# Attention stage: residual add spread over ScalarE, GpSimd and VectorE, with a retimed output schedule and a stage switch

A Trainium2 kernel in raw Bass, reviewed for correctness before it was run.

## The reference

~~~python
import numpy as np
import jax
import jax.numpy as jnp
def _softmax(x, axis=-1):
    return jax.nn.softmax(x, axis=axis)
def _gelu(x):
    return jax.nn.gelu(x, approximate=True)
def _silu(x):
    return jax.nn.silu(x)
def _sigmoid(x):
    return jax.nn.sigmoid(x)
def _layernorm(x, axis=-1, eps=1e-05):
    m = jnp.mean(x, axis=axis, keepdims=True)
    v = jnp.var(x, axis=axis, keepdims=True)
    return (x - m) / jnp.sqrt(v + eps)
def _scatter_add(tgt, idx, src, axis=0):
    return tgt.at[idx].add(src)
def _segment_sum(src, seg, n):
    return jax.ops.segment_sum(src, seg, n)
kernel_name = 'mk_xattn_ffn_d2_seqx_r4_07a3d7'
def setup_inputs(seed: int=0):
    np.random.seed(seed)
    _w = jnp.asarray
    def _rec_inputs():
        import jax
        import jax.numpy as jnp
        _rk = jax.random.key(seed)
        x = 7.22e-05 + 1 * jax.random.normal(jax.random.fold_in(_rk, 1), (4, 1024, 256), jnp.float32)
        _lenS = 1024 - jax.random.randint(jax.random.fold_in(_rk, 7), (4,), 0, max(1, 1024 // 4) + 1, jnp.int32)
        _lenS2 = 154 - jax.random.randint(jax.random.fold_in(_rk, 8), (4,), 0, max(1, 154 // 4) + 1, jnp.int32)
        _ctx_1024P = jax.random.normal(jax.random.fold_in(_rk, 11), (4, 16, 256), jnp.float32)
        _ctx_1024c = jax.random.dirichlet(jax.random.fold_in(_rk, 511), 0.3 * jnp.ones((16,), jnp.float32), (4, 154))
        _ctx_1024t = jnp.einsum('bsk,bkd->bsd', _ctx_1024c, _ctx_1024P)
        _ctx_1024t = _ctx_1024t * jax.lax.rsqrt(jnp.mean(jnp.square(_ctx_1024t)) + 1e-12) * 0.953939
        ctx_1024 = 4.13588e-05 + 0.999923 * (_ctx_1024t + 0.3 * jax.random.normal(jax.random.fold_in(_rk, 611), (4, 154, 256), jnp.float32))
        _validS = jnp.arange(1024)[None, :] < _lenS[:, None]
        _validS2 = jnp.arange(154)[None, :] < _lenS2[:, None]
        _causal = jnp.tril(jnp.ones((1024, 1024), dtype=bool))
        mask_BxSxS2_ik1 = jnp.where(jnp.broadcast_to(_validS2[:, None, :], (4, 1024, 154)), 1, 0).astype(jnp.int32)
        mask_Bx1xSxS2_ff0 = jnp.where(jnp.ones((4, 1, 1024, 154), dtype=bool), 0.0, -1000000000.0).astype(jnp.float32)
        return (x, ctx_1024, mask_BxSxS2_ik1, mask_Bx1xSxS2_ff0)
    x, ctx_1024, mask_BxSxS2_ik1, mask_Bx1xSxS2_ff0 = _rec_inputs()
    def _L0_xattn_setup():
        import jax, jax.numpy as jnp
        import numpy as np
        D_MODEL = 256
        N_HEADS = 16
        D_K = D_MODEL // N_HEADS
        NEG_INF = -1e+30
        key = jax.random.key(seed)
        ks = jax.random.split(key, 12)
        B, S = (4, 512)
        scale = 1.0 / np.sqrt(D_MODEL)
        inp = {'query': jax.random.normal(ks[0], (B, S, D_MODEL), jnp.float32), 'key': jax.random.normal(ks[1], (B, S, D_MODEL), jnp.float32), 'value': jax.random.normal(ks[2], (B, S, D_MODEL), jnp.float32), 'mask': jax.random.randint(ks[3], (B, S, S), 0, 2, jnp.int32), 'w_q': jax.random.normal(ks[4], (D_MODEL, D_MODEL), jnp.float32) * scale, 'b_q': jnp.zeros((D_MODEL,), jnp.float32), 'w_k': jax.random.normal(ks[5], (D_MODEL, D_MODEL), jnp.float32) * scale, 'b_k': jnp.zeros((D_MODEL,), jnp.float32), 'w_v': jax.random.normal(ks[6], (D_MODEL, D_MODEL), jnp.float32) * scale, 'b_v': jnp.zeros((D_MODEL,), jnp.float32), 'w_o': jax.random.normal(ks[7], (D_MODEL, D_MODEL), jnp.float32) * scale, 'b_o': jnp.zeros((D_MODEL,), jnp.float32)}
        return inp
    _L0_xattn_all = _L0_xattn_setup()
    _L0_xattn_in = {k: v for k, v in _L0_xattn_all.items() if k in ('w_q', 'b_q', 'w_k', 'b_k', 'w_v', 'b_v', 'w_o', 'b_o')}
    del _L0_xattn_all
    def _L0_ffn_setup():
        import jax, jax.numpy as jnp
        import numpy as np
        B, S, D, F, E, K = (2, 512, 256, 512, 8, 2)
        key = jax.random.key(seed)
        ks = jax.random.split(key, 5)
        scale = 0.02
        return {'x': jax.random.normal(ks[0], (B, S, D), dtype=jnp.float32), 'Wg': jax.random.normal(ks[1], (E, D), dtype=jnp.float32) * scale, 'W1': jax.random.normal(ks[2], (E, F, D), dtype=jnp.float32) * scale, 'W2': jax.random.normal(ks[3], (E, F, D), dtype=jnp.float32) * scale, 'W3': jax.random.normal(ks[4], (E, D, F), dtype=jnp.float32) * scale}
    _L0_ffn_all = _L0_ffn_setup()
    _L0_ffn_in = {k: v for k, v in _L0_ffn_all.items() if k in ('Wg', 'W1', 'W2', 'W3')}
    del _L0_ffn_all
    def _L1_xattn_setup():
        import jax, jax.numpy as jnp
        import numpy as np
        HIDDEN = 256
        HEADS = 16
        N, T1, T2 = (2, 512, 512)
        def _split_heads(x):
            n, t, e = x.shape
            return x.reshape(n, t, HEADS, e // HEADS).transpose(0, 2, 1, 3)
        key = jax.random.key(seed)
        k1, k2, k3, k4 = jax.random.split(key, 4)
        q = jax.random.normal(k1, (N, T1, HIDDEN), dtype=jnp.float32)
        encoder_k = jax.random.normal(k2, (N, T2, HIDDEN), dtype=jnp.float32)
        encoder_v = jax.random.normal(k3, (N, T2, HIDDEN), dtype=jnp.float32)
        encoder_attention_mask = jnp.zeros((N, 1, T2, T2), dtype=jnp.float32)
        wo_w = jax.random.normal(k4, (HIDDEN, HIDDEN), dtype=jnp.float32) * (1.0 / np.sqrt(HIDDEN))
        wo_b = jnp.zeros((HIDDEN,), dtype=jnp.float32)
        return {'q': q, 'encoder_k': encoder_k, 'encoder_v': encoder_v, 'encoder_attention_mask': encoder_attention_mask, 'wo_w': wo_w, 'wo_b': wo_b}
    _L1_xattn_all = _L1_xattn_setup()
    _L1_xattn_in = {k: v for k, v in _L1_xattn_all.items() if k in ('wo_w', 'wo_b')}
    del _L1_xattn_all
    def _L1_ffn_setup():
        import jax, jax.numpy as jnp
        import numpy as np
        BLOCK = 16
        _GRID = jnp.array([0.0, 0.5, 1.0, 1.5, 2.0, 3.0, 4.0, 6.0], dtype=jnp.float32)
        _MID = jnp.array([0.25, 0.75, 1.25, 1.75, 2.5, 3.5, 5.0], dtype=jnp.float32)
        def fp4_quant_dequant(x):
            shape = x.shape
            xb = x.reshape(shape[:-1] + (shape[-1] // BLOCK, BLOCK))
            scale = jnp.max(jnp.abs(xb), axis=-1, keepdims=True) / 6.0
            scale = jnp.maximum(scale, jnp.float32(1e-12))
            xn = xb / scale
            idx = jnp.searchsorted(_MID, jnp.abs(xn))
            q = _GRID[idx] * jnp.sign(xn) * scale
            return q.reshape(shape)
        def fp4_linear(x, w):
            xq = fp4_quant_dequant(x)
            wq = fp4_quant_dequant(w)
            return jnp.einsum('bsk,nk->bsn', xq, wq)
        key = jax.random.key(seed)
        k1, k2, k3, k4 = jax.random.split(key, 4)
        H, I = (256, 704)
        x = jax.random.normal(k1, (4, 1024, H), dtype=jnp.float32)
        w_gate = jax.random.normal(k2, (I, H), dtype=jnp.float32) * 0.02
        w_up = jax.random.normal(k3, (I, H), dtype=jnp.float32) * 0.02
        w_down = jax.random.normal(k4, (H, I), dtype=jnp.float32) * 0.02
        return {'x': x, 'w_gate': w_gate, 'w_up': w_up, 'w_down': w_down}
    _L1_ffn_all = _L1_ffn_setup()
    _L1_ffn_in = {k: v for k, v in _L1_ffn_all.items() if k in ('w_gate', 'w_up', 'w_down')}
    del _L1_ffn_all
    return {'x': x, 'ctx_1024': ctx_1024, 'mask_BxSxS2_ik1': mask_BxSxS2_ik1, 'mask_Bx1xSxS2_ff0': mask_Bx1xSxS2_ff0, 'L0_xattn_w_q': _L0_xattn_in['w_q'], 'L0_xattn_b_q': _L0_xattn_in['b_q'], 'L0_xattn_w_k': _L0_xattn_in['w_k'], 'L0_xattn_b_k': _L0_xattn_in['b_k'], 'L0_xattn_w_v': _L0_xattn_in['w_v'], 'L0_xattn_b_v': _L0_xattn_in['b_v'], 'L0_xattn_w_o': _L0_xattn_in['w_o'], 'L0_xattn_b_o': _L0_xattn_in['b_o'], 'L0_ffn_Wg': _L0_ffn_in['Wg'], 'L0_ffn_W1': _L0_ffn_in['W1'], 'L0_ffn_W2': _L0_ffn_in['W2'], 'L0_ffn_W3': _L0_ffn_in['W3'], 'L1_xattn_wo_w': _L1_xattn_in['wo_w'], 'L1_xattn_wo_b': _L1_xattn_in['wo_b'], 'L1_ffn_w_gate': _L1_ffn_in['w_gate'], 'L1_ffn_w_up': _L1_ffn_in['w_up'], 'L1_ffn_w_down': _L1_ffn_in['w_down']}
def reference(x, ctx_1024, mask_BxSxS2_ik1, mask_Bx1xSxS2_ff0, L0_xattn_w_q, L0_xattn_b_q, L0_xattn_w_k, L0_xattn_b_k, L0_xattn_w_v, L0_xattn_b_v, L0_xattn_w_o, L0_xattn_b_o, L0_ffn_Wg, L0_ffn_W1, L0_ffn_W2, L0_ffn_W3, L1_xattn_wo_w, L1_xattn_wo_b, L1_ffn_w_gate, L1_ffn_w_up, L1_ffn_w_down):
    import jax
    import jax.numpy as jnp
    def _L0_xattn_ref(query, key, value, mask, w_q, b_q, w_k, b_k, w_v, b_v, w_o, b_o):
        import jax, jax.numpy as jnp
        import numpy as np
        D_MODEL = 256
        N_HEADS = 16
        D_K = D_MODEL // N_HEADS
        NEG_INF = -1e+30
        B, Sq, _ = query.shape
        Sk = key.shape[1]
        Q = (query @ w_q.T + b_q).reshape(B, Sq, N_HEADS, D_K).transpose(0, 2, 1, 3)
        K = (key @ w_k.T + b_k).reshape(B, Sk, N_HEADS, D_K).transpose(0, 2, 1, 3)
        V = (value @ w_v.T + b_v).reshape(B, Sk, N_HEADS, D_K).transpose(0, 2, 1, 3)
        scores = jnp.einsum('bhqd,bhkd->bhqk', Q, K) / jnp.sqrt(jnp.float32(D_K))
        scores = jnp.where(mask[:, None, :, :] == 0, NEG_INF, scores)
        attn = jax.nn.softmax(scores, axis=-1)
        context = jnp.einsum('bhqk,bhkd->bhqd', attn, V)
        context = context.transpose(0, 2, 1, 3).reshape(B, Sq, D_MODEL)
        return context @ w_o.T + b_o
    def _L0_ffn_ref(x, Wg, W1, W2, W3):
        import jax, jax.numpy as jnp
        import numpy as np
        B, S, D, F, E, K = (2, 512, 256, 512, 8, 2)
        k = K
        scores = jnp.einsum('bsd,ed->bse', x, Wg)
        topk_scores, topk_idx = jax.lax.top_k(scores, k)
        topk_probs = jax.nn.softmax(topk_scores, axis=-1)
        h1 = jnp.einsum('bsd,efd->bsef', x, W1)
        h2 = jnp.einsum('bsd,efd->bsef', x, W2)
        hidden = jax.nn.silu(h1) * h2
        expert_out = jnp.einsum('bsef,edf->bsed', hidden, W3)
        onehot = jax.nn.one_hot(topk_idx, scores.shape[-1], dtype=x.dtype)
        gating = jnp.einsum('bsk,bske->bse', topk_probs, onehot)
        return jnp.einsum('bse,bsed->bsd', gating, expert_out)
    def _L1_xattn_ref(q, encoder_k, encoder_v, encoder_attention_mask, wo_w, wo_b):
        import jax, jax.numpy as jnp
        import numpy as np
        HIDDEN = 256
        HEADS = 16
        N, T1, T2 = (2, 512, 512)
        def _split_heads(x):
            n, t, e = x.shape
            return x.reshape(n, t, HEADS, e // HEADS).transpose(0, 2, 1, 3)
        qh = _split_heads(q)
        kh = _split_heads(encoder_k)
        vh = _split_heads(encoder_v)
        scores = jnp.einsum('bhqd,bhkd->bhqk', qh, kh) + encoder_attention_mask
        weights = jax.nn.softmax(scores, axis=-1)
        ctx = jnp.einsum('bhqk,bhkd->bhqd', weights, vh)
        ctx = ctx.transpose(0, 2, 1, 3).reshape(q.shape[0], q.shape[1], -1)
        return jax.nn.relu(ctx @ wo_w.T + wo_b)
    def _L1_ffn_ref(x, w_gate, w_up, w_down):
        import jax, jax.numpy as jnp
        import numpy as np
        BLOCK = 16
        _GRID = jnp.array([0.0, 0.5, 1.0, 1.5, 2.0, 3.0, 4.0, 6.0], dtype=jnp.float32)
        _MID = jnp.array([0.25, 0.75, 1.25, 1.75, 2.5, 3.5, 5.0], dtype=jnp.float32)
        def fp4_quant_dequant(x):
            shape = x.shape
            xb = x.reshape(shape[:-1] + (shape[-1] // BLOCK, BLOCK))
            scale = jnp.max(jnp.abs(xb), axis=-1, keepdims=True) / 6.0
            scale = jnp.maximum(scale, jnp.float32(1e-12))
            xn = xb / scale
            idx = jnp.searchsorted(_MID, jnp.abs(xn))
            q = _GRID[idx] * jnp.sign(xn) * scale
            return q.reshape(shape)
        def fp4_linear(x, w):
            xq = fp4_quant_dequant(x)
            wq = fp4_quant_dequant(w)
            return jnp.einsum('bsk,nk->bsn', xq, wq)
        gate = fp4_linear(x, w_gate)
        y = fp4_linear(x, w_up)
        h = jax.nn.silu(gate) * y
        return fp4_linear(h, w_down)
    x = x + _L0_xattn_ref(_layernorm(x, axis=-1), ctx_1024, ctx_1024, mask_BxSxS2_ik1, L0_xattn_w_q, L0_xattn_b_q, L0_xattn_w_k, L0_xattn_b_k, L0_xattn_w_v, L0_xattn_b_v, L0_xattn_w_o, L0_xattn_b_o)
    x = x + _L0_ffn_ref(_layernorm(x, axis=-1), L0_ffn_Wg, L0_ffn_W1, L0_ffn_W2, L0_ffn_W3)
    x = x + _L1_xattn_ref(_layernorm(x, axis=-1), ctx_1024, ctx_1024, mask_Bx1xSxS2_ff0, L1_xattn_wo_w, L1_xattn_wo_b)
    x = x + _L1_ffn_ref(_layernorm(x, axis=-1), L1_ffn_w_gate, L1_ffn_w_up, L1_ffn_w_down)
    return x
_drawn_inputs = setup_inputs
def setup_inputs(seed=0):
    import zlib
    import numpy as np
    out = dict(_drawn_inputs(seed))
    spreads = {'L0_xattn_b_q': (0.0, 0.364),
     'L0_xattn_b_k': (0.0, 0.8),
     'L0_xattn_b_v': (0.0, 0.1),
     'L0_xattn_b_o': (0.0, 0.1),
     'L1_xattn_wo_b': (0.0, 0.1)}
    factors = {'L0_ffn_Wg': 4.02,
     'L0_ffn_W1': 3.501,
     'L0_ffn_W2': 3.454,
     'L0_ffn_W3': 3.461,
     'L1_ffn_w_gate': 2.733}
    for name, (base, spread) in spreads.items():
        noise = np.random.default_rng([zlib.crc32(name.encode()), seed]).standard_normal(out[name].shape)
        drawn = base * np.exp(spread * noise) if base else spread * noise
        out[name] = jnp.asarray(drawn.astype(out[name].dtype))
    for name, factor in factors.items():
        out[name] = (out[name] * factor).astype(out[name].dtype)
    return out
~~~

## The kernel before

This version passed the check below.

Parts that the change does not touch are left out, as marked.

~~~python
from contextlib import ExitStack, contextmanager
import numpy as np
import concourse.bass as bass
from concourse import mybir
F32, F32R, BF16, I32, U32 = (mybir.dt.float32, mybir.dt.float32r, mybir.dt.bfloat16, mybir.dt.int32,
                             mybir.dt.uint32)
ALU = mybir.AluOpType
ACT = mybir.ActivationFunctionType
AX = mybir.AxisListType
P = 128
LOG_P = 7
B, S, D = 4, 1024, 256
SK = 154
H, DK = 16, 16
TOK = B * S
NT = TOK // P
BLK = 512
NB = TOK // BLK
TPB = BLK // P
KC = D // P
KM, KR = P, SK - P
CTX = B * SK
PAIRS = [(0, 0), (0, 1), (1, 0), (1, 1), (0, 2), (2, 0)]
ROWS = DK * len(PAIRS)
NEG = -1e30
EPS = 1e-5
HPU = 3
UNITS1 = [(u, t) for u in range(-(-H // HPU)) for t in range(TPB)]
NG = 4
# ... lines 30 to 74 left out
def stage_semaphores(nc, prefix):
    used = []
    def sem(name):
        used.append(nc.alloc_semaphore(name=prefix + name))
# ... lines 79 to 105 left out
def normalise_block(e, X, xn, rstd, shift, n, k, xn_ready):
    for t in range(TPB):
        T = n * TPB + t
# ... lines 109 to 115 left out
def prepare_keys(nc, X, stats, fw, x, ctxT, wkT, bk, wvT, bv, key_parts, v_dram):
    with ExitStack() as ctx:
        def sb(name, shape, dt=F32):
            return ctx.enter_context(nc.sbuf_tensor("pk_" + name, shape, dt))
# ... lines 120 to 127 left out
        ps = ctx.enter_context(nc.psum_tensor("pk_ps", [P, 8, BLK], F32))
# ... lines 129 to 135 left out
        def _(e):
            e.memset(fw[:], 0.0).then_inc(fw_zeroed, 1)
            e.wait_ge(fw_zeroed, 1)
        @block.sync
        def _(e):
            e.dma_start(cT[:], ctxT.rearrange("(c p) t -> p c t", p=P)).then_inc(w_loaded, 16)
            e.dma_start(wk[:], wkT.rearrange("(c p) t -> p c t", p=P)).then_inc(w_loaded, 16)
            e.dma_start(wv[:], wvT.rearrange("(c p) t -> p c t", p=P)).then_inc(w_loaded, 16)
            e.dma_start(bks[:], bk).then_inc(w_loaded, 16)
            e.dma_start(bvs[:], bv.partition_broadcast(P)).then_inc(w_loaded, 16)
            for q in range(4):
                e.dma_start(X[:, q * 8:q * 8 + 8, :], x[q * 8:q * 8 + 8].rearrange("n p d -> p n d")
                            ).then_inc(x_loaded[q], 16)
            for l, steps in ((1, 4), (0, 8)):
                e.wait_ge(cut, steps)
                for i in range(3):
                    e.dma_start(key_parts[l, i].rearrange("(c p) t -> p c t", p=P), parts[l][:, i, :, :]
# ... lines 153 to 159 left out
        def _(e):
            e.wait_ge(w_loaded, 80)
            for m in range(KC):
                for a in range(2):
# ... lines 164 to 176 left out
        def _(e):
            e.wait_ge(w_loaded, 80)
            def split(src, p, n):
                e.tensor_copy(p[:, 0], src).then_inc(cut, 1)
# ... lines 181 to 187 left out
            def quarter_stats(q):
                e.wait_ge(x_loaded[q], 16)
                with e.Fori(0, NT // 16) as i:
                    for t in range(4):
                        tile_stats(e, X, stats, q * (NT // 4) + 4 * i + t).then_inc(x_stats, 1)
            split(cT[:], parts[1], 0)
            quarter_stats(0)
            for m in range(KC):
                for a in range(2):
                    e.wait_ge(k_ready, 2 * m + a + 1)
                    e.tensor_scalar(kf[:, m, a * half:(a + 1) * half], ps[:, 2 * m + a, 0:half],
                                    bks[:, m:m + 1], DK ** -0.5, ALU.add, ALU.mult).then_inc(k_taken, 1)
            e.wait_ge(k_taken, 4)
            split(kf[:], parts[0], 4)
# ... lines 202 to 208 left out
            quarter_stats(3)
            e.wait_ge(x_stats, NT)
def prepare_queries(nc, X, stats, ident, query_parts, wqT=None, bq=None):
    tag = "q0_" if wqT is not None else "q1_"
    with ExitStack() as ctx:
        def sb(name, shape, dt=F32):
            return ctx.enter_context(nc.sbuf_tensor(tag + name, shape, dt))
# ... lines 216 to 221 left out
        tp = ctx.enter_context(nc.psum_tensor(tag + "tp", [P, 2, KC, BLK], F32))
        qp = ctx.enter_context(nc.psum_tensor(tag + "qp", [P, 2, KC, BLK], F32))
# ... lines 224 to 231 left out
        def _(e):
            if project:
                e.dma_start(wq[:], wqT.rearrange("(c p) t -> p c t", p=P)).then_inc(w_loaded, 16)
                e.dma_start(bqs[:], bq).then_inc(w_loaded, 16)
            def body(n, k, i, more):
                e.wait_ge(part2, n + 1)
# ... lines 238 to 240 left out
            for k in range(2):
                e.wait_ge(stored[k], 16 * (NB // 2))
        @block.scalar
        def _(e):
            ln_scalar(e)
            e.wait_ge(norm_ready, 1)
            e.wait_ge(w_loaded if project else zero_bias, 32 if project else 1)
            def body(n, k, i, more):
                if more:
# ... lines 250 to 261 left out
        def _(e):
            def turn(n, k):
                e.wait_ge(xn_ready, TPB * (n + 1))
                if reused(n):
                    e.wait_ge(xnT_ready if project else rest_ready, KC * (n - 1))
                transpose_block(e, tp, xn, ident, k, tp_ready)
            def body(n, k, i, more):
# ... lines 269 to 279 left out
            if project:
                e.wait_ge(w_loaded, 32)
            for k in range(2):
                turn(k, k)
            block_pairs(e, body)
        @block.vector
        def _(e):
# ... lines 287 to 309 left out
            if project:
                e.wait_ge(w_loaded, 32)
            else:
                e.memset(bqs[:], 0.0).then_inc(zero_bias, 1)
# ... lines 314 to 319 left out
def attention(nc, tag, X, stats, ident, ident_b, query_parts, key_parts, v_dram, mask, maskT, woT, bo, exact_mask, relu,
              prefetch=None):
    MDT = F32R if exact_mask else BF16
    NMP = 2 if exact_mask else 1
    with ExitStack() as ctx:
        def sb(name, shape, dt=F32):
            return ctx.enter_context(nc.sbuf_tensor(tag + name, shape, dt))
        def pb(name, shape, dt=F32):
            return ctx.enter_context(nc.psum_tensor(tag + name, shape, dt))
        sem = ctx.enter_context(stage_semaphores(nc, tag))
        QS = sb("QS", [P, 2, H, BLK], BF16)
# ... lines 331 to 335 left out
        raw2, raw2r = sb("raw2", [P, 2, BLK], mask.dtype), sb("raw2r", [P, 2, BLK], mask.dtype)
        M1 = raw1 if exact_mask else sb("M1", [P, 2, TPB, SK])
        M2, M2r = sb("M2", [P, NMP, 2, BLK], MDT), sb("M2r", [P, NMP, 2, BLK], MDT)
        identm = sb("identm", [P, P], MDT)
        spread_f, spread = sb("spread_f", [P, P]), sb("spread", [P, P], MDT)
        E = sb("E", [P, 2, 5, BLK])
        CT = sb("CT", [P, 2, NG, BLK])
        rmax = sb("rmax", [P, 2, TPB, H])
        nrest = sb("nrest", [P, 2, 2, TPB, H])
        nparts = sb("nparts", [P, 2, TPB, 3, H], BF16)
        nT = sb("nT", [3 * H, 2, BLK], BF16)
        rsum, cn, cnT = sb("rsum", [P, H]), sb("cn", [P, D]), sb("cnT", [P, KC, P])
        wo, bos, o = sb("wo", [P, KC, D]), sb("bo", [P, D]), sb("o", [P, D])
        S2 = pb("S2", [P, 2, BLK])
        S1 = pb("S1", [P, 2, BLK])
        CX = pb("CX", [P, 2, BLK])
        Y0 = pb("Y0", [P, BLK])
        Y1 = pb("Y1", [P, BLK])
        Y0b = Y0[:].bitcast(BF16)
        w_loaded, v_clear, ones_set, spread_set, k2_ones = (
            sem(s) for s in ("w_loaded", "v_clear", "ones_set", "spread_set", "k2_ones"))
        q_loaded = [[sem(f"q_loaded{k}_{g}") for g in range(NG)] for k in range(2)]
        q_first = [sem(f"q_first{k}") for k in range(2)]
        n_loaded = [sem(f"n_loaded{k}") for k in range(2)]
        raw_loaded = [sem(f"raw_loaded{k}") for k in range(2)]
        k1_loaded, v_loaded, k2_ready, v2_ready, mask1_ready, mask2_high, mask2_ready = (
            sem(s) for s in ("k1_loaded", "v_loaded", "k2_ready", "v2_ready", "mask1_ready", "mask2_high",
                             "mask2_ready"))
        s1_ready, max_done, nparts_step, nT_in_psum, nT_ready = (
            sem(s) for s in ("s1_ready", "max_done", "nparts_step", "nT_in_psum", "nT_ready"))
        s2_ready, exp_done, pv_done, ct_ready = (sem(s) for s in ("s2_ready", "exp_done", "pv_done", "ct_ready"))
        c_ready, rsum_ready, cn_ready, ct2_ready, cnT_ready, o_ready, o_taken, x_ready = (
            sem(s) for s in ("c_ready", "rsum_ready", "cn_ready", "ct2_ready", "cnT_ready", "o_ready", "o_taken",
                             "x_ready"))
        x_stats = sem("x_stats")
        def batches(e, body):
            body(0, True, False)
            with e.Fori(1, B - 1) as b:
                body(b, False, False)
            body(B - 1, False, True)
        OUT_FROM, OUT_EVERY, NT_AT = 4, 4, 15
        OUT_STEPS = {OUT_FROM + OUT_EVERY * t + step: (t, step) for t in range(TPB) for step in range(3)}
        OUT_BEFORE_NT = sum(step == 0 and u < NT_AT for u, (_, step) in OUT_STEPS.items())
        def pass1_units(u):
            return range(min(NU1, -(-NU1 * u // (NT_AT - 1))), min(NU1, -(-NU1 * (u + 1) // (NT_AT - 1))))
        def out_step(u):
            return OUT_STEPS.get(u, (None, None))
        block = ctx.enter_context(nc.Block())
        @block.sync
        def _(e):
            def load_first_queries(n):
                for r, (qi, _) in enumerate(PAIRS):
                    e.dma_start(QS[r * DK:(r + 1) * DK, n, :, :],
# ... lines 389 to 412 left out
            load_first_queries(0)
            e.dma_start(wo[:], woT.rearrange("(c p) t -> p c t", p=P)).then_inc(w_loaded, 16)
            e.dma_start(bos[:], bo.partition_broadcast(P)).then_inc(w_loaded, 16)
            e.wait_ge(v_clear, 5)
            load_values(0)
# ... lines 418 to 425 left out
            if prefetch is not None:
                prefetch(e)
            def body(b, first, last):
                for k in range(2):
                    n = 2 * b + k
                    for g in range(NG):
# ... lines 432 to 439 left out
                        if not last:
                            if g == 0:
                                wait_apart(e, mask2_ready, 2 * (n + 1))
                                e.wait_ge(max_done, NU1 * (n + 1)) if exact_mask else e.wait_ge(mask1_ready, n + 1)
                                load_masks(n + 2, b + 1, k)
                            e.wait_ge(s2_ready, NU2 * n + 5 * (g + 1))
                            load_queries(n + 2, k, g)
            batches(e, body)
        @block.gpsimd
        def _(e):
# ... lines 450 to 452 left out
            e.memset(spread_f[:], 0.0).then_inc(v_clear, 1)
            e.memset(M2r[:], 0.0).then_inc(v_clear, 1) if not exact_mask else e.memset(
                M2r[:].bitcast(F32), 0.0).then_inc(v_clear, 1)
            e.wait_ge(v_clear, 5)
# ... lines 457 to 473 left out
            def convert2(n, b, k):
                wait_apart(e, raw_loaded[k], 48 * (b + 1))
                if not (isinstance(n, int) and n < 2):
                    wait_apart(e, s2_ready, NU2 * (n - 1))
                pairs = ((raw2[:, k, :], M2[:, :, k, :]), (raw2r[0:KR, k, :], M2r[0:KR, :, k, :]))
                for m, (raw, out) in enumerate(pairs):
# ... lines 480 to 486 left out
            def spread_values(b):
                e.wait_ge(v_loaded, 80 * (b + 1))
                if not (isinstance(b, int) and b == 0):
                    wait_apart(e, pv_done, NU2 * 2 * b)
                e.tensor_copy(V2[:, :, 0:DK], Vn[:].rearrange("p (h d) -> p h d", h=H)).then_inc(v2_ready, 1)
                for j in range(4):
                    r = slice(32 * j, 32 * j + 32)
                    wait_apart(e, v2_ready, 5 * b + j + 1)
                    e.tensor_copy(VR[r, :, 32 * j:32 * j + DK],
                                  Vr[r, :].rearrange("p (g j d) -> p j g d", g=NG, j=4)[:, j]
                                  ).then_inc(v2_ready, 1)
                wait_apart(e, v2_ready, 5 * b + 5)
            convert1(0, 0, 0)
            convert2(0, 0, 0)
            spread_values(0)
            convert1(1, 0, 1)
            def body(b, first, last):
                if not first:
                    spread_values(b)
                for k in range(2):
                    n = 2 * b + k
                    if not (last and k == 1):
                        convert2(n + 1, b if k == 0 else b + 1, 1 - k)
                    if not last:
                        convert1(n + 2, b + 1, k)
            batches(e, body)
        @block.tensor
        def _(e):
            e.wait_ge(spread_set, 6)
            e.wait_ge(w_loaded, 32)
            def pass1(n, b, k, v):
                u, t = UNITS1[v]
                heads = range(HPU * u, min(H, HPU * (u + 1)))
                if v == 0:
                    e.wait_ge(k1_loaded, 96 * (b + 1))
                if t == 0:
                    for g in sorted({h // 4 for h in heads}):
                        if isinstance(b, int) and b == 0:
# ... lines 525 to 543 left out
            def scores(n, k, u):
                g, j = UNITS2[u]
                if not (isinstance(n, int) and n == 0 and u < 2):
                    e.wait_ge(exp_done, NU2 * n + u - 1)
                bank = S2[:, u % 2, :]
                m_in, m_w = (M2r, spread) if j < 0 else (M2, identm)
# ... lines 550 to 560 left out
            def values(n, g):
                if not (isinstance(n, int) and n == 0 and g < 2):
                    e.wait_ge(ct_ready, NG * n + g - 1)
                e.wait_ge(exp_done, NU2 * n + 5 * g + 5)
                bank = CX[:, g % 2, :]
                e.matmul(bank, VR[:, g, :], E[:, g % 2, 0, :], start=True, stop=False,
                         skip_group_check=True).then_inc(pv_done, 1)
                for j in range(4):
                    e.matmul(bank[32 * j:32 * j + 32], V2[:, 4 * g + j, :], E[:, g % 2, 1 + j, :], start=False,
                             stop=(j == 3), skip_group_check=True).then_inc(pv_done, 1)
            def out(n, k, t, step, turned):
                T = TPB * n + t
# ... lines 573 to 580 left out
                if step == 1:
                    e.wait_ge(cn_ready, T + 1)
                    if not (isinstance(T, int) and T == 0):
                        e.wait_ge(o_taken, T)
                    for c in range(KC):
                        mm = e.transpose(Y1[:, c * P:(c + 1) * P], cn[:, c * P:(c + 1) * P], ident[:])
                    mm.then_inc(ct2_ready, 1)
                if step == 2:
                    e.wait_ge(cnT_ready, T + 1)
                    for c in range(KC):
                        mm = e.matmul(Y1[:, D:2 * D], cnT[:, c, :], wo[:, c, :], start=(c == 0),
                                      stop=(c == KC - 1))
                    mm.then_inc(o_ready, 1)
            for v in range(NU1):
                pass1(0, 0, 0, v)
            turn_max(0, 0, None)
            def body(b, first, last):
                for k in range(2):
                    n = 2 * b + k
# ... lines 600 to 628 left out
        @block.scalar
        def _(e):
            def evacuate(n, k, g):
                e.wait_ge(pv_done, NU2 * n + 5 * g + 5)
                if not (isinstance(n, int) and n < 2):
                    e.wait_ge(c_ready, TPB * (n - 1))
                e.activation(CT[:, k, g, :], CX[:, g % 2, :], ACT.Copy).then_inc(ct_ready, 1)
            def context_T(T):
                e.wait_ge(ct2_ready, T + 1)
                if not (isinstance(T, int) and T == 0):
                    e.wait_ge(o_ready, T)
                e.activation(cnT[:].rearrange("p c t -> p (c t)"), Y1[:, 0:D], ACT.Copy).then_inc(cnT_ready, 1)
            def turned_block(b, k):
                e.wait_ge(nT_in_psum, 2 * b + k + 1)
                if not (isinstance(b, int) and b == 0):
                    e.wait_ge(n_loaded[k], 48 * b)
                e.activation(nT[:, k, :], Y0b[0:3 * H, 0:BLK], ACT.Copy).then_inc(nT_ready, 1)
            turned_block(0, 0)
            def body(b, first, last):
                for k in range(2):
                    n = 2 * b + k
                    ahead, behind = not (last and k == 1), not (first and k == 0)
                    for u in range(NU2):
                        g, j = UNITS2[u]
                        e.wait_ge(s2_ready, NU2 * n + u + 1)
                        if not (isinstance(n, int) and n == 0 and g < 2):
                            e.wait_ge(pv_done, NU2 * n + 5 * (g - 1) + j - 3)
                        e.activation(E[:, g % 2, j + 1, :], S2[:, u % 2, :], ACT.Exp).then_inc(exp_done, 1)
                        if ahead and u == NT_AT:
                            turned_block(b + k, 1 - k)
                        t, step = out_step(u)
                        if behind and step == 1:
                            context_T(TPB * (n - 1) + t)
                        if u % 5 == 3 and u > 3:
                            evacuate(n, k, u // 5 - 1)
                    evacuate(n, k, NG - 1)
            batches(e, body)
# ... lines 666 to 668 left out
        def _(e):
            def maxima(n, b, k, v):
                u, t = UNITS1[v]
                wait_apart(e, s1_ready, NU1 * n + v + 1)
                if v == 0:
                    wait_apart(e, raw_loaded[k], 48 * (b + 1)) if exact_mask else wait_apart(e, mask1_ready, n + 1)
                    if not (isinstance(n, int) and n < 2):
                        wait_apart(e, nparts_step, 5 * (n - 1))
# ... lines 677 to 682 left out
            def cut_max(n, b, k):
# ... lines 684 to 687 left out
                p = [nparts[:, k, :, i, :] for i in range(3)]
                e.tensor_scalar(p[0], rmax[:, k], -1.0, None, ALU.mult).then_inc(nparts_step, 1)
                e.wait_ge(nparts_step, 5 * n + 1)
                e.scalar_tensor_tensor(out=r[0], in0=rmax[:, k], scalar=-1.0, in1=p[0], op0=ALU.mult,
# ... lines 692 to 698 left out
            def normalise(T):
                e.wait_ge(c_ready, T + 1)
                y = Y0[:].rearrange("p (h w) -> p h w", w=32)
                if not (isinstance(T, int) and T == 0):
                    e.wait_ge(cn_ready, T)
                e.reciprocal(rsum[:], y[:, :, DK]).then_inc(rsum_ready, 1)
                e.wait_ge(rsum_ready, T + 1)
                if not (isinstance(T, int) and T == 0):
                    e.wait_ge(ct2_ready, T)
                e.tensor_tensor(cn[:].rearrange("p (h d) -> p h d", h=H), y[:, :, 0:DK],
                                rsum[:].unsqueeze(2).to_broadcast([P, H, DK]), ALU.mult).then_inc(cn_ready, 1)
            def residual(T):
                e.wait_ge(o_ready, T + 1)
                if not (isinstance(T, int) and T == 0):
                    e.wait_ge(x_ready, T)
                e.tensor_tensor(o[:], Y1[:, D:2 * D], bos[:], ALU.add).then_inc(o_taken, 1)
                e.wait_ge(o_taken, T + 1)
                e.scalar_tensor_tensor(out=X[:, T, :], in0=o[:], scalar=0.0, in1=X[:, T, :],
                                       op0=ALU.max if relu else ALU.add, op1=ALU.add).then_inc(x_ready, 1)
                e.wait_ge(x_ready, T + 1)
                tile_stats(e, X, stats, T).then_inc(x_stats, 1)
            def copy_keys(b):
                e.wait_ge(k1_loaded, 96 * (b + 1))
                if not (isinstance(b, int) and b == 0):
                    e.wait_ge(s2_ready, NU2 * 2 * b)
                e.tensor_copy(K2[0:ROWS].rearrange("p h s -> p (h s)").bitcast(F32),
                              K1[0:ROWS].rearrange("p h s -> p (h s)").bitcast(F32)).then_inc(k2_ready, 1)
            e.memset(K2[ROWS:P, :, :], 1.0).then_inc(k2_ones, 1)
            e.wait_ge(w_loaded, 32)
            copy_keys(0)
            for v in range(NU1):
                maxima(0, 0, 0, v)
            cut_max(0, 0, 0)
            def body(b, first, last):
                if not first:
                    copy_keys(b)
                for k in range(2):
                    n = 2 * b + k
                    ahead, behind = not (last and k == 1), not (first and k == 0)
                    for u in range(NU2):
                        if ahead:
                            for v in pass1_units(u):
                                maxima(n + 1, b + k, 1 - k, v)
                            if u == NT_AT - 2:
                                cut_max(n + 1, b + k, 1 - k)
                        t, step = out_step(u)
                        if behind and step == 0:
                            normalise(TPB * (n - 1) + t)
                        if behind and step == 2:
                            residual(TPB * (n - 1) + t)
            batches(e, body)
            normalise(TPB * (NB - 1))
            for t in range(TPB):
                if t + 1 < TPB:
                    normalise(TPB * (NB - 1) + t + 1)
                residual(TPB * (NB - 1) + t)
            e.wait_ge(x_stats, NT)
FI = 704
FIC = -(-FI // P)
LAST = FI - (FIC - 1) * P
HALF = FI // 2
QB = 16
ROUND = 1.5 * 2.0 ** 22
TIE_DOWN = 1.0 - 2.0 ** -22
EXPONENT = 0x7F800000
def quantiser(sb, name, width):
    blocks = [sb(f"{name}_{s}", [P, width // QB]) for s in ("amax", "scale", "inv")]
    return (*blocks, sb(f"{name}_v", [P, width]), sb(f"{name}_m", [P, width]))
def by_block(ap):
# ... lines 768 to 783 left out
MEASURE_STEPS = 6
# ... lines 785 to 792 left out
GU, DN = 2 * FIC * D, KC * FI
def fp4_weights(fw):
    return (fw[:, 0:GU].rearrange("p (a d) -> p a d", d=D),
            fw[:, GU:GU + DN].rearrange("p (a f) -> p a f", f=FI))
def load_fp4_weights(e, fw, w_gate, w_up, w_down, loaded):
    gu, dn = fp4_weights(fw)
    for s, w in enumerate((w_gate, w_up)):
# ... lines 800 to 804 left out
NE, FE = 8, 512
FC = FE // P
TOP = 2
MB = (TOP * TOK + NE * (P - 1)) // P + 1
assert MB % 2 == 0
WSHARE = -(-(GU + DN) // (MB // 2 - 3) // QB) * QB
FW = WSHARE * (MB // 2 - 3)
def mixture_of_experts(nc, X, stats, ident, xn_dram, acc_dram, wgT, W1, w1_loaded, w2T, w3T, fw, w_gate, w_up, w_down):
    with ExitStack() as outer:
        W2 = outer.enter_context(nc.sbuf_tensor("m_W2", [P, NE, KC, FE], F32))
        W3 = outer.enter_context(nc.sbuf_tensor("m_W3", [P, NE, FC, D], F32))
        best = outer.enter_context(nc.sbuf_tensor("m_best", [P, NT, 8], F32))
        best_i = outer.enter_context(nc.sbuf_tensor("m_best_i", [P, NT, 8], U32))
        row_of = outer.enter_context(nc.sbuf_tensor("m_row_of", [P, MB], U32))
        gate_of = outer.enter_context(nc.sbuf_tensor("m_gate_of", [P, MB], F32))
        expert_of = outer.enter_context(nc.sbuf_tensor("m_expert_of", [P, MB], I32))
# ... lines 821 to 827 left out
def route(nc, X, stats, ident, xn_dram, acc_dram, wgT, w2T, w3T, W2, W3, best, best_i, w_loaded,
              acc_stored):
    with ExitStack() as ctx:
        def sb(name, shape, dt=F32):
            return ctx.enter_context(nc.sbuf_tensor("r_" + name, shape, dt))
# ... lines 833 to 837 left out
        tp = ctx.enter_context(nc.psum_tensor("r_tp", [P, 2, KC, BLK], F32))
        lg = ctx.enter_context(nc.psum_tensor("r_lg", [P, 2, BLK], F32))
# ... lines 840 to 848 left out
        def _(e):
            e.dma_start(wg[:], wgT.rearrange("(c p) t -> p c t", p=P)).then_inc(wg_loaded, 16)
            e.wait_ge(zeroed, 1)
            e.dma_start(acc_dram[TOK:TOK + P, :], zero[:]).then_inc(stored, 16)
            e.dma_start(xn_dram[TOK:TOK + P, :], zero[:]).then_inc(stored, 16)
            def body(n, k, i, more):
                e.wait_ge(xn_ready, TPB * (n + 1))
                e.dma_start(xn_v[:, bass.ts(n, TPB), :], xn[:, k]).then_inc(xn_stored[k], 16)
            block_pairs(e, body)
            for x in range(NE):
                e.dma_start(W2[:, x], w2T[x].rearrange("(c p) f -> p c f", p=P)).then_inc(w_loaded, 16)
                e.dma_start(W3[:, x], w3T[x].rearrange("(c p) f -> p c f", p=P)).then_inc(w_loaded, 16)
            e.dma_start(acc_v, X[:]).then_inc(acc_stored, 16)
            e.wait_ge(stored, 32)
            for k in range(2):
                e.wait_ge(xn_stored[k], 16 * (NB // 2))
        @block.scalar
        def _(e):
# ... lines 867 to 899 left out
        def _(e):
# ... lines 901 to 906 left out
            def body(n, k, i, more):
# ... lines 908 to 910 left out
                for t in range(TPB):
                    e.max(top[:, k, t, :], lg[:, k, t * NE:(t + 1) * NE]).then_inc(best_ready, 1)
                if more:
                    context(n + 2, k)
# ... lines 915 to 918 left out
                e.wait_ge(index_ready, TPB * (n + 1))
                e.tensor_copy(best[:, bass.ts(n, TPB), :], top[:, k]).then_inc(kept, 1)
                e.tensor_copy(best_i[:, bass.ts(n, TPB), :], top_i[:, k]).then_inc(kept, 1)
            e.memset(zero[:], 0.0).then_inc(zeroed, 1)
            ln_vector(e)
            for k in range(2):
                context(k, k)
            block_pairs(e, body)
            e.wait_ge(kept, 2 * NB)
SG = 4
def sort_pairs(nc, ident, best, best_i, row_of, gate_of, expert_of):
    with ExitStack() as ctx:
        def sb(name, shape, dt=F32):
            return ctx.enter_context(nc.sbuf_tensor("s_" + name, shape, dt))
# ... lines 933 to 957 left out
        ps = ctx.enter_context(nc.psum_tensor("s_ps", [P, 3, BLK], F32))
# ... lines 959 to 1081 left out
def experts(nc, X, stats, ident, xn_dram, acc_dram, W1, W2, W3, row_of, gate_of, expert_of, fw,
            w_gate, w_up, w_down, w1_loaded, w_loaded, acc_stored):
    with ExitStack() as ctx:
        def sb(name, shape, dt=F32):
            return ctx.enter_context(nc.sbuf_tensor("e_" + name, shape, dt))
        def pb(name, shape):
            return ctx.enter_context(nc.psum_tensor("e_" + name, shape, F32))
# ... lines 1089 to 1278 left out
def transpose_weights(nc, ident, fw, wgu, wd):
    with ExitStack() as ctx:
        sem = ctx.enter_context(stage_semaphores(nc, "w_"))
        gu, dn = fp4_weights(fw)
        tp = ctx.enter_context(nc.psum_tensor("w_tp", [P, 8, BLK], F32))
# ... lines 1284 to 1314 left out
def fp4_feed_forward(nc, X, stats, ident, fw, y):
    with ExitStack() as ctx:
        def sb(name, shape, dt=F32):
            return ctx.enter_context(nc.sbuf_tensor("f_" + name, shape, dt))
        def pb(name, shape):
            return ctx.enter_context(nc.psum_tensor("f_" + name, shape, F32))
# ... lines 1321 to 1361 left out
        def _(e):
            ln_scalar(e)
            e.wait_ge(norm_ready, 1)
            def normalise(t, k):
                if late(t, 2):
                    e.wait_ge(x_measured, t - 1)
                e.activation(xn[:, k, :], X[:, t, :], ACT.Identity, bias=shift[:, bass.ds(t, 1)],
                             scale=rstd[:, bass.ds(t, 1)]).then_inc(xn_ready, 1)
            def x_T(t, k):
                e.wait_ge(xt_ready, t + 1)
                if late(t, 2):
                    e.wait_ge(gu_ready, 2 * (t - 1))
                e.activation(xqT[:, k, 0].rearrange("p c t -> p (c t)"), xt[:, 0:D], ACT.Copy).then_inc(x_high, 1)
            def silu(t, k):
                e.wait_ge(gu_ready, 2 * t + 1)
# ... lines 1377 to 1380 left out
            def h_T(t, k):
# ... lines 1382 to 1384 left out
                for dst, src in h_pieces(k):
                    e.activation(dst[0], src, ACT.Copy).then_inc(h_high, 1)
            def output(t, k, half):
                e.wait_ge(yp_ready, t + 1)
                if late(t, 2):
                    e.wait_ge(stored[k], 16 * half)
                e.activation(o[:, k, :], yp[:, 0:D], ACT.Copy).then_inc(o_ready, 1)
            def body(e, t, k, half):
                if there(t, 3):
# ... lines 1394 to 1408 left out
        def _(e):
            ln_vector(e)
            def measure(x, h):
# ... lines 1412 to 1424 left out
                for i in range(MEASURE_STEPS):
                    for q, src, chain, measured, t in both:
                        if i > 0:
                            e.wait_ge(chain, (MEASURE_STEPS - 1) * t + i)
                        fp4_measure_step(e, q, src, i).then_inc(chain if i < MEASURE_STEPS - 1 else measured, 1)
            def x_rest(t, k):
                e.wait_ge(x_high, t + 1)
# ... lines 1432 to 1434 left out
            def h_rest(t, k):
                for i, (dst, src) in enumerate(h_pieces(k)):
                    e.wait_ge(h_high, 3 * t + (1 if i == 0 else 3))
                    e.tensor_tensor(dst[1], src, dst[0].bitcast(F32), ALU.subtract).then_inc(h_low, 1)
            def hidden(t, k):
# ... lines 1440 to 1443 left out
                e.tensor_tensor(hid[:].rearrange("p (a f) -> p a f", a=2), up[:, :, 0:HALF],
                                act[:, k, :].rearrange("p (a f) -> p a f", a=2), ALU.mult).then_inc(hid_ready, 1)
            def add(t, k):
                e.wait_ge(h_measured, t + 1)
                fp4_add(e, q_h[k]).then_inc(h_added, 1)
# ... lines 1449 to 1463 left out
        def _(e):
            def finish_x(t, k):
# ... lines 1466 to 1469 left out
                def chain(ins):
                    count[0] = count[0] + 1
                    ins.then_inc(x_step, 1)
                    e.wait_ge(x_step, count[0])
                fp4_scale(e, q_x[k]).then_inc(x_step, 1)
                chain(fp4_add(e, q_x[k]))
                chain(fp4_subtract(e, q_x[k]))
# ... lines 1477 to 1494 left out
        def _(e):
# ... lines 1496 to 1523 left out
            def down(t, k):
                e.wait_ge(h_low, 3 * (t + 1))
                if late(t, 1):
                    e.wait_ge(o_ready, t)
                for c in range(FIC):
                    n = P if c < FIC - 1 else LAST
# ... lines 1530 to 1546 left out
        def _(e):
            def body(e, t, k, half):
                if there(t, -2):
                    e.wait_ge(o_ready, t - 1)
                    e.dma_start(y[t - 2], o[:, k, :]).then_inc(stored[k], 16)
            steps(body)(e)
            for k in range(2):
                e.wait_ge(stored[k], 16 * (NT // 2))
def xattn_ffn_kernel(nc, a, out):
    with ExitStack() as ctx:
        X = ctx.enter_context(nc.sbuf_tensor("X", [P, NT, D], F32))
        stats = ctx.enter_context(nc.sbuf_tensor("stats", [P, NT, 6], F32))
        ident = ctx.enter_context(nc.sbuf_tensor("ident", [P, P], F32))
        ident_b = ctx.enter_context(nc.sbuf_tensor("ident_b", [P, P], BF16))
        def dram(name, shape, dt=F32):
            return nc.dram_tensor(name, shape, dt, kind="Internal").ap()
# ... lines 1563 to 1566 left out
        fw = ctx.enter_context(nc.sbuf_tensor("fw", [P, FW], F32))
        constants(nc, ident, ident_b)
        prepare_keys(nc, X, stats, fw, a["x"].rearrange("b (t p) d -> (b t) p d", p=P), a["ctxT"], a["wkT"], a["bk"],
                     a["wvT"], a["bv"], key_parts, v_dram)
        prepare_queries(nc, X, stats, ident, query_parts, a["wqT"], a["bq"])
        with ExitStack() as layer:
            W1 = layer.enter_context(nc.sbuf_tensor("W1", [P, NE, KC, FE], F32))
            sem = layer.enter_context(stage_semaphores(nc, "w1_"))
            w1_loaded = sem("loaded")
            def load_w1(e):
                for x in range(NE):
                    e.dma_start(W1[:, x], a["w1T"][x].rearrange("(c p) f -> p c f", p=P)).then_inc(w1_loaded, 16)
            attention(nc, "a0_", X, stats, ident, ident_b, query_parts, key_parts[0], v_dram,
                      a["mask0"].rearrange("b (t p) s -> (b t) p s", p=P), a["mask0T"], a["woT"], a["bo"],
                      False, False, load_w1)
            mixture_of_experts(nc, X, stats, ident, xn_dram, acc_dram, a["wgT"], W1, w1_loaded, a["w2T"], a["w3T"],
                               fw, a["w_gate"], a["w_up"], a["w_down"])
        prepare_queries(nc, X, stats, ident, query_parts)
        attention(nc, "a1_", X, stats, ident, ident_b, query_parts, key_parts[1], a["ctx"],
                  a["mask1"].rearrange("b o (t p) s -> (b o t) p s", p=P), a["mask1T"], a["wo1T"], a["bo1"],
                  True, True)
        fp4_feed_forward(nc, X, stats, ident, fw,
                         out.rearrange("b (t p) d -> (b t) p d", p=P))
def kernel(**inputs):
    import numpy as _np
    import concourse.bacc as _bacc
    from concourse import mybir as _mybir
    from concourse.bass_utils import run_bass_kernel_spmd as _run
    def arr(name):
        return _np.asarray(inputs[name])
    laid = {
        "x": arr("x"), "ctx": arr("ctx_1024"), "ctxT": arr("ctx_1024").reshape(CTX, D).T,
        "mask0": arr("mask_BxSxS2_ik1"), "mask0T": arr("mask_BxSxS2_ik1").transpose(0, 2, 1),
        "mask1": arr("mask_Bx1xSxS2_ff0"), "mask1T": arr("mask_Bx1xSxS2_ff0")[:, 0].transpose(0, 2, 1),
        "wqT": arr("L0_xattn_w_q").T, "bq": arr("L0_xattn_b_q").reshape(KC, P).T, "wkT": arr("L0_xattn_w_k").T,
# ... lines 1602 to 1610 left out
    for name, v in laid.items():
        v = _np.ascontiguousarray(v)
        arrays[f"in_{name}"] = v
        args[name] = nc.dram_tensor(f"in_{name}", v.shape, _mybir.dt.from_np(v.dtype), kind="ExternalInput").ap()
    out = nc.dram_tensor("out_x", (B, S, D), _mybir.dt.from_np(_np.dtype("float32")), kind="ExternalOutput").ap()
# ... lines 1616 to 1619 left out
~~~

## The change

The change takes the output-projection tail off VectorE inside the attention loop. ScalarE copies each projected tile out of PSUM into a four-tile buffer. GpSimd adds the bias, applies ReLU where asked and adds the residual for a whole block at once, and VectorE takes the layer-norm statistics one block later. The output steps start one unit earlier and the max transposes two units later, so the first output step of all four tiles of a block precedes the turn. A module constant `STAGES`, set to 4, can cut the kernel short for debugging.

~~~diff
--- before.py
+++ after.py
@@ -344,9 +344,9 @@
         nrest = sb("nrest", [P, 2, 2, TPB, H])
         nparts = sb("nparts", [P, 2, TPB, 3, H], BF16)
         nT = sb("nT", [3 * H, 2, BLK], BF16)
         rsum, cn, cnT = sb("rsum", [P, H]), sb("cn", [P, D]), sb("cnT", [P, KC, P])
-        wo, bos, o = sb("wo", [P, KC, D]), sb("bo", [P, D]), sb("o", [P, D])
+        wo, bos, o = sb("wo", [P, KC, D]), sb("bo", [P, D]), sb("o", [P, TPB, D])
         S2 = pb("S2", [P, 2, BLK])
         S1 = pb("S1", [P, 2, BLK])
         CX = pb("CX", [P, 2, BLK])
         Y0 = pb("Y0", [P, BLK])
@@ -366,15 +366,15 @@
         s2_ready, exp_done, pv_done, ct_ready = (sem(s) for s in ("s2_ready", "exp_done", "pv_done", "ct_ready"))
         c_ready, rsum_ready, cn_ready, ct2_ready, cnT_ready, o_ready, o_taken, x_ready = (
             sem(s) for s in ("c_ready", "rsum_ready", "cn_ready", "ct2_ready", "cnT_ready", "o_ready", "o_taken",
                              "x_ready"))
-        x_stats = sem("x_stats")
+        x_step, x_last, x_stats = sem("x_step"), sem("x_last"), sem("x_stats")
         def batches(e, body):
             body(0, True, False)
             with e.Fori(1, B - 1) as b:
                 body(b, False, False)
             body(B - 1, False, True)
-        OUT_FROM, OUT_EVERY, NT_AT = 4, 4, 15
+        OUT_FROM, OUT_EVERY, NT_AT = 3, 4, 17
         OUT_STEPS = {OUT_FROM + OUT_EVERY * t + step: (t, step) for t in range(TPB) for step in range(3)}
         OUT_BEFORE_NT = sum(step == 0 and u < NT_AT for u, (_, step) in OUT_STEPS.items())
         def pass1_units(u):
             return range(min(NU1, -(-NU1 * u // (NT_AT - 1))), min(NU1, -(-NU1 * (u + 1) // (NT_AT - 1))))
@@ -495,8 +495,20 @@
                     e.tensor_copy(VR[r, :, 32 * j:32 * j + DK],
                                   Vr[r, :].rearrange("p (g j d) -> p j g d", g=NG, j=4)[:, j]
                                   ).then_inc(v2_ready, 1)
                 wait_apart(e, v2_ready, 5 * b + 5)
+            def residuals(n):
+                bias = bos[:].unsqueeze(1).to_broadcast([P, TPB, D])
+                steps = 2 if relu else 1
+                rows = X[:, bass.ts(n - 1, TPB), :]
+                e.wait_ge(w_loaded, 32)
+                e.wait_ge(o_taken, TPB * n)
+                e.tensor_tensor(o[:], o[:], bias, ALU.add).then_inc(x_step, 1)
+                e.wait_ge(x_step, steps * (n - 1) + 1)
+                if relu:
+                    e.tensor_scalar(o[:], o[:], 0.0, None, ALU.max).then_inc(x_step, 1)
+                    e.wait_ge(x_step, steps * n)
+                e.tensor_tensor(rows, o[:], rows, ALU.add).then_inc(x_ready, 1)
             convert1(0, 0, 0)
             convert2(0, 0, 0)
             spread_values(0)
             convert1(1, 0, 1)
@@ -508,8 +520,10 @@
                     if not (last and k == 1):
                         convert2(n + 1, b if k == 0 else b + 1, 1 - k)
                     if not last:
                         convert1(n + 2, b + 1, k)
+                    if not (first and k == 0):
+                        residuals(n)
             batches(e, body)
         @block.tensor
         def _(e):
             e.wait_ge(spread_set, 6)
@@ -637,8 +651,13 @@
                 e.wait_ge(ct2_ready, T + 1)
                 if not (isinstance(T, int) and T == 0):
                     e.wait_ge(o_ready, T)
                 e.activation(cnT[:].rearrange("p c t -> p (c t)"), Y1[:, 0:D], ACT.Copy).then_inc(cnT_ready, 1)
+            def take_out(n, t):
+                e.wait_ge(o_ready, TPB * (n - 1) + t + 1)
+                if t == 0 and not (isinstance(n, int) and n < 2):
+                    e.wait_ge(x_ready, n - 1)
+                e.activation(o[:, t, :], Y1[:, D:2 * D], ACT.Copy).then_inc(o_taken, 1)
             def turned_block(b, k):
                 e.wait_ge(nT_in_psum, 2 * b + k + 1)
                 if not (isinstance(b, int) and b == 0):
                     e.wait_ge(n_loaded[k], 48 * b)
@@ -649,8 +668,11 @@
                     n = 2 * b + k
                     ahead, behind = not (last and k == 1), not (first and k == 0)
                     for u in range(NU2):
                         g, j = UNITS2[u]
+                        t, step = out_step(u - 1)
+                        if behind and step == 2:
+                            take_out(n, t)
                         e.wait_ge(s2_ready, NU2 * n + u + 1)
                         if not (isinstance(n, int) and n == 0 and g < 2):
                             e.wait_ge(pv_done, NU2 * n + 5 * (g - 1) + j - 3)
                         e.activation(E[:, g % 2, j + 1, :], S2[:, u % 2, :], ACT.Exp).then_inc(exp_done, 1)
@@ -708,15 +730,15 @@
                 e.tensor_tensor(cn[:].rearrange("p (h d) -> p h d", h=H), y[:, :, 0:DK],
                                 rsum[:].unsqueeze(2).to_broadcast([P, H, DK]), ALU.mult).then_inc(cn_ready, 1)
             def residual(T):
                 e.wait_ge(o_ready, T + 1)
-                if not (isinstance(T, int) and T == 0):
-                    e.wait_ge(x_ready, T)
-                e.tensor_tensor(o[:], Y1[:, D:2 * D], bos[:], ALU.add).then_inc(o_taken, 1)
+                e.wait_ge(x_ready, NB - 1)
+                t = T % TPB
+                e.tensor_tensor(o[:, t, :], Y1[:, D:2 * D], bos[:], ALU.add).then_inc(o_taken, 1)
                 e.wait_ge(o_taken, T + 1)
-                e.scalar_tensor_tensor(out=X[:, T, :], in0=o[:], scalar=0.0, in1=X[:, T, :],
-                                       op0=ALU.max if relu else ALU.add, op1=ALU.add).then_inc(x_ready, 1)
-                e.wait_ge(x_ready, T + 1)
+                e.scalar_tensor_tensor(out=X[:, T, :], in0=o[:, t, :], scalar=0.0, in1=X[:, T, :],
+                                       op0=ALU.max if relu else ALU.add, op1=ALU.add).then_inc(x_last, 1)
+                e.wait_ge(x_last, t + 1)
                 tile_stats(e, X, stats, T).then_inc(x_stats, 1)
             def copy_keys(b):
                 e.wait_ge(k1_loaded, 96 * (b + 1))
                 if not (isinstance(b, int) and b == 0):
@@ -743,16 +765,18 @@
                                 cut_max(n + 1, b + k, 1 - k)
                         t, step = out_step(u)
                         if behind and step == 0:
                             normalise(TPB * (n - 1) + t)
-                        if behind and step == 2:
-                            residual(TPB * (n - 1) + t)
+                        if u >= NU2 - TPB and not (isinstance(n, int) and n < 2):
+                            e.wait_ge(x_ready, n - 1)
+                            tile_stats(e, X, stats, TPB * (n - 2) + u - (NU2 - TPB)).then_inc(x_stats, 1)
             batches(e, body)
             normalise(TPB * (NB - 1))
             for t in range(TPB):
                 if t + 1 < TPB:
                     normalise(TPB * (NB - 1) + t + 1)
                 residual(TPB * (NB - 1) + t)
+                tile_stats(e, X, stats, TPB * (NB - 2) + t).then_inc(x_stats, 1)
             e.wait_ge(x_stats, NT)
 FI = 704
 FIC = -(-FI // P)
 LAST = FI - (FIC - 1) * P
@@ -1578,16 +1602,26 @@
                     e.dma_start(W1[:, x], a["w1T"][x].rearrange("(c p) f -> p c f", p=P)).then_inc(w1_loaded, 16)
             attention(nc, "a0_", X, stats, ident, ident_b, query_parts, key_parts[0], v_dram,
                       a["mask0"].rearrange("b (t p) s -> (b t) p s", p=P), a["mask0T"], a["woT"], a["bo"],
                       False, False, load_w1)
-            mixture_of_experts(nc, X, stats, ident, xn_dram, acc_dram, a["wgT"], W1, w1_loaded, a["w2T"], a["w3T"],
+            if STAGES >= 2:
+                mixture_of_experts(nc, X, stats, ident, xn_dram, acc_dram, a["wgT"], W1, w1_loaded, a["w2T"], a["w3T"],
                                fw, a["w_gate"], a["w_up"], a["w_down"])
-        prepare_queries(nc, X, stats, ident, query_parts)
-        attention(nc, "a1_", X, stats, ident, ident_b, query_parts, key_parts[1], a["ctx"],
-                  a["mask1"].rearrange("b o (t p) s -> (b o t) p s", p=P), a["mask1T"], a["wo1T"], a["bo1"],
-                  True, True)
-        fp4_feed_forward(nc, X, stats, ident, fw,
-                         out.rearrange("b (t p) d -> (b t) p d", p=P))
+        if STAGES >= 3:
+            prepare_queries(nc, X, stats, ident, query_parts)
+            attention(nc, "a1_", X, stats, ident, ident_b, query_parts, key_parts[1], a["ctx"],
+                      a["mask1"].rearrange("b o (t p) s -> (b o t) p s", p=P),
+                      a["mask1T"], a["wo1T"], a["bo1"], True, True)
+        y = out.rearrange("b (t p) d -> (b t) p d", p=P)
+        if STAGES >= 4:
+            fp4_feed_forward(nc, X, stats, ident, fw, y)
+        else:
+            with nc.semaphore("dbg") as dbg, nc.Block() as block:
+                @block.sync
+                def _(e):
+                    e.dma_start(y.rearrange("n p d -> p n d"), X[:]).then_inc(dbg, 16)
+                    e.wait_ge(dbg, 16)
+STAGES = 4
 def kernel(**inputs):
     import numpy as _np
     import concourse.bacc as _bacc
     from concourse import mybir as _mybir
~~~

## The check

The check is the build for the chip, then a run in the instruction-level simulator with its race detector on. The run must end, and the outputs must be finite and agree with the reference within bounds. The ways it can end:

A. it passes
B. a data race: two accesses to the same memory (SBUF, PSUM or DRAM) that nothing orders, a PSUM bank conflict among them
C. a semaphore race: a wait that different increments can meet, or an increment or clear that is not ordered with a wait and can change what the wait sees
D. deadlock or hang: instructions wait on each other for ever, whether the build finds the cycle, the simulator stops, or the run times out
E. NaN or inf turns up in an output or on the way
F. wrong values: finite, but they differ from the reference by more than the check allows
G. a read of memory that was never written or still holds another tile's data, or an access out of bounds
H. the build refuses the kernel: no space, an operand or instruction that the hardware rules do not allow, or a check of the builder such as low-precision accumulation
I. the chip stops the program with an error

## The review, before the run

Constants used below: NB = 8, TPB = 4, NU1 = 24, NU2 = 20, NT = 32. Output steps now fall at u = 3–5, 7–9, 11–13 and 15–17.

**`o` buffer.**
- ScalarE writes it in `take_out(n, t)` at the top of u = 6, 10, 14, 18. GpSimd reads and rewrites it in `residuals(n)` after `e.wait_ge(o_taken, TPB * n)`. Four copies per block for n = 1..7 give exactly 4n.
- Reuse is guarded at t = 0 by `e.wait_ge(x_ready, n - 1)`. `residuals(m)` leaves `x_ready` at m, so the previous block's add has finished. Later t follow in ScalarE order.
- All four slices are written before GpSimd reads, so nothing unwritten is read.

**`x_step`.** One step per call without ReLU gives thresholds n. Two with ReLU give 2n-1 and 2n. Both match the increments.

**`o_taken` has two incrementers.** ScalarE takes it to 28. VectorE's tail adds 29..32, but only after `e.wait_ge(x_ready, NB - 1)`, which follows GpSimd's wait for 28. TensorE's wait for 28 precedes the `o_ready` that VectorE needs for T = 28. No wait can be met by the wrong increment.

**Y1 bank.** Transposes into columns 0:D wait for `o_taken` ≥ T, so they cannot collide with ScalarE's read of D:2D. The projection waits for `cnT_ready`. VectorE reads Y1 only in the tail, where `o_taken` guards it again.

**ScalarE/TensorE cycle.** `take_out` for step 2 at tensor unit u-1 stands after exp u-1. `scores` at unit u-1 needs only exps through u-3, and a lookahead of two still needs at most exp u-1. `context_T` for that tile ran at u-2. The next tile's step 1 needs a copy made two units earlier. No cycle.

**GpSimd order.** In iteration n, `convert2(n+1)` and `convert1(n+2)` come before `residuals(n)`, and their inputs are available early in block n. `residuals(n)` waits for u = 18 of block n, which needs nothing GpSimd does later. `spread_values(b)` now follows `residuals(2b-1)`; it already needed the previous batch's `pv_done`, so it is delayed but not blocked.

**Statistics.** VectorE handles block n-2 at u = 16..19 for n = 2..7, giving 24 tiles. The tail does block 6 and block 7, eight more, so `x_stats` reaches 32. `x_ready` ≥ n-1 is the increment that follows the X write for block n-2.

**Tail.** `residual` writes `o[:, t, :]` only after `x_ready` = 7. `x_last` counts 1..4.

**Y0 and the retiming.** `OUT_BEFORE_NT` goes from 3 to 4. `pass1_units` still covers 24 units by u = 15, where `cut_max` runs. `normalise` for t = 3 follows at the same u, so a turn at unit 16 or 17 waiting for four `cn_ready` can be met. The next write of Y0, at u = 3 of the next block, should follow that block's scores. Those need the DMAed maxima and therefore come after ScalarE's read of `Y0b`. The tensor body is not shown, so this place deserves the least trust: a turn at u = 15 that waits for four `cn_ready` would deadlock.

**Space.** `o` grows by 3 KiB. In the first attention, the resident X, `fw`, W1 and constants are about 86,080 bytes. The attention tensors, with the hidden ones estimated, are about 122,400. The total is near 208,500. The Trainium skill's SBUF page gives about 208 KiB usable, or 212,992 bytes. It fits, but narrowly.

**Operands and numerics.** GpSimd touches only SBUF (`o`, `bos`, X), never PSUM. The bias load is covered by `w_loaded` ≥ 32. Each dependent GpSimd pair has a wait. The fp32 arithmetic is the same sum in the same order, with ReLU before the residual.

**Stage switch.** `STAGES = 4` runs every stage, and the debug store is not emitted.

Chances: A 79%, B 4%, C 2%, D 6%, E 1%, F 2%, G 1%, H 5%, I 0%.

Forecast: A

## The result

The version passed the check.

## Which parts matter

Each of these was run through the same check:

- the change without its part at lines 499 to 512 (from `convert1(0, 0, 0)`) of the kernel before: deadlocked ("DeadlockException: Deadlock detected! / simulate(): machine quiescent with 18 timeline(s) still parked — deadlock: /   core 0 I-14437: parked on SemWait { wait: SyncWait { sync_type: semaphore, id: 132, ant_name: Some("a0_s2_ready"), wait_mode: sem_ge_reg, wait_value: None, wait_reg: Some("SP_tmp_1208") }, receive_overhead_ns: 0 }")
- the change without its part at lines 712 to 748 (from `if not (isinstance(T, int) and T == 0):`) of the kernel before: was refused by the build ("AssertionError: tensor_tensor free size mismatch: AP[0] has 1024 elements per partition, AP[1] has 256 elements per partition /   line 771, in _: batches(e, body) /   line 372, in batches: body(0, True, False)")
- the change without its part at lines 755 to 1589 (from `e.wait_ge(x_stats, NT)`) of the kernel before: deadlocked ("DeadlockException: Deadlock detected! / simulate(): machine quiescent with 5 timeline(s) still parked — deadlock: /   core 0 I-5317: parked on SemWait { wait: SyncWait { sync_type: semaphore, id: 146, ant_name: Some("a0_x_stats"), wait_mode: sem_ge_imm, wait_value: Some(32), wait_reg: None }, receive_overhead_ns: 11 }")

## Why

The change holds because each buffer and counter handed to a new engine came with a wait that matches its new count. Three parts were left out in turn, and each of those versions failed. The first and third failures turn on counts that can be taken from the code. The second only shows that the two shapes of `o` cannot be mixed.

**`o`, from ScalarE to GpSimd and back.** `take_out` fills slots at u = 6, 10, 14 and 18 of a block. GpSimd then waits `e.wait_ge(o_taken, TPB * n)`, which needs 4n copies. The next block's first copy waits `e.wait_ge(x_ready, n - 1)`, which `residuals(n - 1)` satisfies.

The run without the `residuals(n)` call shows that this wait is live. `residuals` is the only code that raises `x_ready`. At block n = 2 ScalarE stands in `take_out(2, 0)`, before its exp for u = 6, and waits for a 1 that never comes. Its exps then stop at 46. `scores` waits for `NU2 * n + u - 1`, so `s2_ready` can reach 48 at most, while SP's second group needs 40 + 10 = 50. The message names `a0_s2_ready` with a register threshold, which fits. It prints neither value, and it does not say which engine stopped first. Waiting for n instead of n - 1 would also hang: the copy would wait for the add that consumes it (not run).

**Shape of `o`.** It is now `[P, TPB, D]`, so the old whole-tile `residual` no longer fits. Without the VectorE part the build refused: 1024 elements against 256. The kept tail writes `o[:, t, :]` after `e.wait_ge(x_ready, NB - 1)`, when GpSimd's last read is over.

**Statistics.** The loop covers blocks n - 2 for n = 2..7, which is 24 tiles. The tail adds four from `residual` and four from `tile_stats(e, X, stats, TPB * (NB - 2) + t)`. Without the last part VectorE can count only 28. It parked on `a0_x_stats` at `wait_value: Some(32)`. Leaving that part out also removes the stage switch, but the stop lies in the first attention, and the missing four account for it.

`residuals(m)` writes block m - 1 and leaves `x_ready` at m, so the wait for n - 1 covers block n - 2 exactly. Taking block n - 1 there would read rows that GpSimd may still be writing (not run).

**Split counters.** `x_ready` now counts blocks, and the tail counts its tiles in `x_last`. Each has one incrementing engine. `o_taken` has two, but VectorE's increments start only after `x_ready` reaches 7, which comes after GpSimd's wait for 28.

**Y1.** ScalarE reads columns D:2D of a bank whose other half TensorE writes. Tile T's transposes wait `e.wait_ge(o_taken, T)`, so the copy of tile T - 1 is over. The projection waits `cnT_ready`, so ScalarE's read of 0:D is over too.

**Retiming.** `OUT_BEFORE_NT` becomes 4. The maxima units end at u = 15, `cut_max` runs at that u, and `normalise` for t = 3 follows it. The pass shows that the TensorE side agrees with these positions in the simulator.

**Not settled.** No run changed only the schedule constants, only `take_out`, or only the `x_step` waits. The ordering of Y0 between the turn and the output transposes rests on the pass alone. The build accepted the space, but no run shows the margin.

## On a chip

Nothing shown ran on a chip, so real engine timing and the gain from moving work off VectorE are open. The Trainium skill's PSUM page says two engines accessing the same bank and quadrant at the same time collide even on disjoint columns. Y1 avoids that through the `o_taken` and `cnT_ready` waits in the code, while for Y0 only the simulator pass speaks.

## The review in hindsight

The forecast was right, and the counting decided it. The review worked out 4n copies against `o_taken`, and the `x_ready` offset of one block. It counted 24 + 8 statistics against `NT`. The runs bear on two of these: without the call nothing raises `x_ready` and the pipeline stops, which shows that the wait is live but does not test its offset, and without the extra tail statistics the wait for 32 is never met.

The step that cleared the ScalarE and TensorE cycle also held. It placed each copy after exp u - 1 and two units before the next tile's step 1 transposes, and the full version ran to its end.

The place it trusted least, Y0 and the retimed turn, was left as a "should" and was not closed. The pass answers it for the simulator, without showing which wait does the work. The figure of about 208,500 bytes was an estimate. The build confirms only that the tensors fit.

## What to carry to other kernels

When work moves to another engine and changes from per tile to per block, recount every semaphore in its new unit: who increments it, on which trips, and what each wait needs at the first and last trip. When a step is deferred by a block, count the items that the loop no longer reaches, because the tail must supply them. In the run without the tail's extra statistics, four missing counts left a wait for 32 unmet. A missing producer can surface as a wait on another engine and another semaphore, so trace back from the parked instruction to the counter that nobody raises.
